# A change to a kernel

A Trainium2 kernel in raw Bass. Each change is traced through the code before it is run; then its result is given, and at the end why.

## The inputs

The reference program's inputs, by name, type and shape:

~~~text
x: float32 [100000, 64]
src: int32 [50000]
dst: int32 [50000]
edge_type_8: int32 [50000]
node_type_4: int32 [100000]
L0_gnn_k_lin: float32 [4, 64, 64]
L0_gnn_q_lin: float32 [4, 64, 64]
L0_gnn_v_lin: float32 [4, 64, 64]
L0_gnn_a_lin: float32 [4, 64, 64]
L0_gnn_rel_att: float32 [8, 64, 64]
L0_gnn_rel_msg: float32 [8, 64, 64]
L0_gnn_rel_pri: float32 [8]
L0_gnn_skip: float32 [4]
L1_gnn_proj_cosim: float32 [64, 64]
L1_gnn_W_ffn: float32 [64, 64]
L1_gnn_b_ffn: float32 [64]
L2_gnn_W0: float32 [64, 128]
L2_gnn_b0: float32 [128]
L2_gnn_W1: float32 [128, 64]
L2_gnn_b1: float32 [64]
L3_gnn_Wq: float32 [64, 64]
L3_gnn_bq: float32 [64]
L3_gnn_Wk: float32 [64, 64]
L3_gnn_bk: float32 [64]
L3_gnn_Wv: float32 [64, 64]
L3_gnn_bv: float32 [64]
L3_gnn_Wo: float32 [64, 64]
L3_gnn_bo: float32 [64]
L3_gnn_Wf: float32 [64, 64]
L3_gnn_bf: float32 [64]
L3_gnn_gamma: float32 [64]
L3_gnn_beta: float32 [64]
~~~

## The kernel

This version passes the check below. Parts that the changes do not touch are left out, as marked.

~~~python
from contextlib import ExitStack
import numpy as np
import concourse.bass as bass
from concourse import mybir
P = 128
D = 64
NODES = 100000
EDGES = 50000
GE = 512
TU = GE // P
U = 3
NG = -(-EDGES // (GE * U)) * U
EP = NG * GE
CH = EP // P
GN = 1024
RN = GN // P
NP = NG * GN
PADN = NODES
TW = 68
FAR = 8388608.0
BIG = 1.7e38
# ... lines 22 to 28 stand in the diff
BF16 = mybir.dt.bfloat16
ALU = mybir.AluOpType
ACT = mybir.ActivationFunctionType
AX = mybir.AxisListType.X
CONST_COLS = [("ident", 128), ("ones", 128), ("heads", 128), ("types", 4), ("rels", 4), ("less_rels", 4), ("eps", 1)]
WEIGHT_COLS = [
    ("q", 256), ("kv", 256), ("att", 256), ("msg", 256), ("pri", 4), ("a", 256), ("skip", 256),
    ("proj", 64), ("ffnT", 64), ("bffn", 1), ("bffn_row", 64),
    ("w0", 128), ("b0", 1), ("w1", 64), ("b1", 1), ("b1_row", 64),
    ("wq", 64), ("bq", 1), ("wk", 64), ("bk", 1), ("wv", 64), ("bv", 1),
# ... lines 39 to 49 left out
class Step:
# ... lines 51 to 54 left out
    def on(self):
        return not isinstance(self.n, int) or 0 <= self.n < NG
    def first(self):
        return isinstance(self.n, int) and self.n == 0
def run_groups(eng, body, u=U, tail=LAST):
    for n in range(NG + tail):
        body(Step(n, n // u, n % u, u))
def wait(eng, sem, value, passed=None):
    if isinstance(value, int) and value <= 0:
        return
    eng.wait_ge(sem, value)
    if passed is not None and not isinstance(value, int):
        eng.sem_inc(passed, 1)
class Chain:
    def __init__(self, eng, sem, step, per):
        self.eng, self.sem, self.base, self.per, self.i = eng, sem, step.n * per, per, 0
    def link(self, ins):
        self.i += 1
        assert self.i <= self.per
        ins.then_inc(self.sem, 1)
        self.eng.wait_ge(self.sem, self.base + self.i)
# ... lines 76 to 83 left out
class Norm:
# ... lines 85 to 120 left out
    def root(self, a, st, eps):
        a.wait_ge(self.summed, st.n + 1)
        a.activation(self.std[:, :], self.ss[:, :], ACT.Sqrt, bias=eps, scale=1.0 / D).then_inc(self.rooted, 1)
# ... lines 124 to 129 left out
class Small:
    def __init__(self, s, name, rows=RN):
# ... lines 132 to 145 left out
    def root(self, a, st, eps):
        a.wait_ge(self.summed, st.n + 1)
        wait(a, self.inverted, st.n)
        a.activation(self.std[:, :], self.ss[:, :], ACT.Sqrt, bias=eps, scale=1.0 / D).then_inc(self.rooted, 1)
# ... lines 150 to 152 left out
class Scope:
# ... lines 154 to 160 left out
    def sb(self, name, shape, dt=F32):
        return self.ctx.enter_context(self.nc.sbuf_tensor(f"{self.tag}_{name}", shape, dt))
    def ps(self, name, shape, dt=F32):
        return self.ctx.enter_context(self.nc.psum_tensor(f"{self.tag}_ps_{name}", shape, dt))
    def sem(self, name):
        self.used.append(self.nc.alloc_semaphore(f"{self.tag}_s_{name}"))
        return self.used[-1]
    def sems(self, name, n=U):
        return [self.sem(f"{name}{i}") for i in range(n)]
    def norm(self, name, rows):
        return Norm(self.sb, self.sem, f"{self.tag}_{name}", rows)
def edge_rows(table, at, width=D):
    return table[bass.ds(at, GE), :].rearrange("(u p) f -> p u f", p=P)
def node_rows(table, at):
    return table[bass.ds(at, GN), :].rearrange("(p j) f -> p j f", j=RN)
def over_parts(row, at, parts):
    return row[bass.ds(at, GE)].partition_broadcast(parts)
class Env:
    pass
def build(nc, x, node_type, src_idx, dst_idx, etype_row, dst_row, chunk_id, edge_id, consts, weights, out):
# ... lines 181 to 185 left out
    e.T0 = dram("t0", [NP, TW])
    e.XD = dram("xd", [EP, TW])
# ... lines 188 to 201 left out
    with ExitStack() as ctx:
        keep = Scope(nc, ctx, "keep")
        e.pe_passed, e.sp_passed, e.pool_passed = [keep.sem(f"{n}_passed") for n in ("pe", "sp", "pool")]
        e.cst = keep.sb("consts", [P, CONST_W])
        e.wts = keep.sb("weights", [P, WEIGHT_W])
        e.C = {n: e.cst[:, a:b] for n, (a, b) in CONST_AT.items()}
        e.W = {n: e.wts[:, a:b] for n, (a, b) in WEIGHT_AT.items()}
        e.relu_b = keep.sb("relu_b", [P, D])
        e.bq8 = keep.sb("bq8", [P, 1])
        e.bfo = keep.sb("bfo", [P, D])
        e.bfo_cent = keep.sb("bfo_cent", [P, D])
        e.bfo_beta = keep.sb("bfo_beta", [P, D])
# ... lines 214 to 219 stand in the diff
        e.scat_ptr = keep.sb("scat_ptr", [P, CH], I32)
        e.scat_out = keep.sb("scat_out", [P, CH], I32)
        e.ptr_pay = keep.sb("ptr_pay", [P, CH, 2])
        e.ptrs = keep.sb("ptrs", [P, CH, 2])
        e.has = keep.sb("has", [P, CH])
        e.gate = keep.sb("gate", [P, CH])
        e.idx1 = keep.sb("idx1", [P, CH], I32)
        e.idxsd = keep.sb("idxsd", [P, CH], I32)
        e.idx2 = keep.sb("idx2", [P, CH], I32)
        e.segc = keep.sb("segc", [P, CH])
        e.segn = keep.sb("segn", [P, CH])
        tables(nc, e, dst_row, chunk_id, edge_id, src_idx, dst_idx, node_type, consts, weights)
        dense(nc, e, NG)
        scores(nc, e)
        softmax(nc, e)
        attend(nc, e)
        difference(nc, e)
        propagate(nc, e)
# ... lines 238 to 244 stand in the diff
        dst = s.sb("dst", [P, CH], I32)
        prv = s.sb("prev", [P, CH], I32)
        nxt = s.sb("next", [P, CH], I32)
        eid = s.sb("eid", [P, CH])
        eid_major = s.sb("eid_major", [P, CH])
# ... lines 250 to 252 left out
        ends = s.sb("ends", [P, P])
        carry = s.sb("carry", [P, 1])
        sig = s.sb("sig", [P, 256])
        row_sum = s.sb("row_sum", [P, 1])
        b1_cent, left, wide, total = [s.sb(n, [P, D]) for n in ("b1_cent", "left", "wide", "total")]
# ... lines 258 to 266 stand in the diff
        loaded, chain, turned, carried, stored, back = [s.sem(n) for n in
# ... lines 268 to 275 stand in the diff
                pool.dma_start(e.gather0[:, :, 0:TU], src_idx).then_inc(idx_in, 16)
                pool.dma_start(e.gather0[:, :, TU:2 * TU], dst_idx).then_inc(idx_in, 16)
                pool.dma_start(eid_major[:, :], edge_id).then_inc(idx_in, 16)
                wait(pool, meta_done, 1, e.pool_passed)
                rows_of = lambda t: t.rearrange("(p j) -> p j", j=CH)
# ... lines 281 to 283 left out
                wait(pool, stored, 48, e.pool_passed)
# ... lines 285 to 289 left out
            def _(sp):
                chunks = lambda off: dst_row[off:off + EP].rearrange("(p j) -> p j", j=CH)
                sp.dma_start(e.wts[:, :], weights).then_inc(weights_in, 16)
                sp.dma_start(dst[:, :], chunks(1)).then_inc(loaded, 16)
                sp.dma_start(prv[:, :], chunks(0)).then_inc(loaded, 16)
# ... lines 295 to 322 stand in the diff
                    ins.then_inc(chain, 1)
                    v.wait_ge(chain, n[0])
                v.wait_ge(loaded, 80)
                link(v.tensor_tensor(e.segc[:, :], dst[:, :], prv[:, :], ALU.is_equal))
                link(v.tensor_tensor(e.segn[:, :], dst[:, :], nxt[:, :], ALU.is_equal))
# ... lines 328 to 342 left out
                for half in range(2):
                    link(v.tensor_copy(e.a_pair[half * D:(half + 1) * D, :, :], a_types[:, :, half, :]))
                    link(v.tensor_copy(e.msg_twice[:, :, half, :], e.W["msg"].rearrange("p (c m) -> p c m", c=4)))
# ... lines 346 to 353 left out
                link(v.tensor_tensor(e.bfo_beta[:, :], e.bfo[:, :], e.W["beta"], ALU.add))
                for to, w in ((e.W["wfx"][:, 0:D], e.W["wfx"][:, 0:D]), (e.W["wob"][:, 0:D], e.W["wob"][:, 0:D]),
                              (e.W["wf2"][:, 0:D], e.W["wf2"][:, 0:D]), (e.W["wf2"][:, P:P + D], e.W["wf2"][:, P:P + D]),
                              (e.bfo_cent[:, :], e.bfo[:, :])):
                    link(v.tensor_reduce(row_sum[:, :], w, AX, ALU.add))
                    link(v.tensor_scalar(row_sum[:, :], row_sum[:, :], 1.0 / D, None, ALU.mult))
                    link(v.tensor_scalar(to, w, row_sum[:, 0:1], None, ALU.subtract))
                link(v.tensor_copy(e.w1_pair[:, 0, :], e.W["w1"]))
                link(v.tensor_reduce(row_sum[:, :], e.W["w1"], AX, ALU.add))
                link(v.tensor_scalar(row_sum[:, :], row_sum[:, :], 1.0 / D, None, ALU.mult))
                link(v.tensor_scalar(e.w1_pair[:, 1, :], e.W["w1"], row_sum[:, 0:1], None, ALU.subtract))
                link(v.tensor_reduce(row_sum[:, :], e.W["b1_row"], AX, ALU.add))
# ... lines 366 to 373 stand in the diff
                        link(v.tensor_copy(piece[:, :], left[:, :]))
                        link(v.tensor_copy(wide[:, :], piece[:, :]))
                        link(v.tensor_tensor(left[:, :], left[:, :], wide[:, :], ALU.subtract))
# ... lines 377 to 392 stand in the diff
                v.tensor_copy(e.ptr_pay[:, :, 0], eid_major[:, :])
                v.tensor_copy(e.ptr_pay[:, :, 1], ps_major[2][:, :])
                link(v.tensor_copy(dstf[:, :, :], e.gather0[:, :, TU:2 * TU]))
                v.scalar_tensor_tensor(out=by_group(e.scat_out[:, :]), in0=by_group(ps_major[0][:, :]), scalar=FAR,
                                       in1=dstf[:, :, :], op0=ALU.mult, op1=ALU.add)
                link(v.tensor_scalar(by_group(tmp[:, :]), dstf[:, :, :], TW / 2.0, TW / 2.0 - 1.0, ALU.mult, ALU.add))
# ... lines 399 to 413 left out
class Dense:
    PARTS = 4
    ON_V = 4
    def __init__(self, s, e, first, count):
        self.s, self.e, self.first, self.count = s, e, first, count
        slots = lambda name, n=U: [s.sb(f"d{name}_{i}", [P, RN, D]) for i in range(n)]
        one = lambda name: s.sb(f"d{name}", [P, RN, D])
        self.xin, self.x2, self.c2, self.h2, self.x3, self.h3, self.x4 = [
# ... lines 422 to 427 left out
        self.ps_hid = [s.ps(f"dhid{half}", [P, GE]) for half in range(2)]
        self.ps_m, self.ps_h = s.ps("dm", [P, RN, 2, D]), s.ps("dh", [P, RN, 2, D])
        self.n2, self.n3, self.n4 = Small(s, "dn2"), Small(s, "dn3"), Small(s, "dn4")
        self.x_in, self.h2_out, self.h3_out, self.x4_out = [s.sems(n) for n in ("dxi", "dh2o", "dh3o", "dx4o")]
# ... lines 432 to 437 left out
        self.rows = lambda b: b.unsqueeze(1).broadcast_to([P, RN, D])
    def on(self, b):
        return 0 <= b.n < self.count
    def at(self, b):
        return (self.first + b.n) * GN
    def steps(self):
        return self.count + 4
    def sync(self, sp, st):
        if self.on(st):
            wait(sp, self.x2_done, st.n - (U - 1), self.e.sp_passed)
            sp.dma_start(self.xin[st.s][:, :, :], node_rows(self.e.x, self.at(st))).then_inc(self.x_in[st.s], 16)
        b = st.back(2)
        if self.on(b):
            wait(sp, self.h2_done, b.n + 1, self.e.sp_passed)
            sp.dma_start(node_rows(self.e.U2, self.at(b) + EP), self.h2[b.s][:, :, :]).then_inc(self.h2_out[b.s], 16)
        b = st.back(4)
        if self.on(b):
            wait(sp, self.h3_done, b.n + 1, self.e.sp_passed)
            wait(sp, self.h3_rows, b.n + 1, self.e.sp_passed)
            sp.dma_start(node_rows(self.e.U3, self.at(b) + EP), self.h3[b.s][:, :, :]).then_inc(self.h3_out[b.s], 16)
        b = st.back(6)
        if self.on(b):
            wait(sp, self.x4_done, b.n + 1, self.e.sp_passed)
            sp.dma_start(node_rows(self.e.out, self.at(b)), self.x4[b.s][:, :, :]).then_inc(self.x4_out[b.s], 16)
    def sync_end(self, sp):
        for sems in (self.h2_out, self.h3_out, self.x4_out):
            for i in range(U):
                wait(sp, sems[i], 16 * len(range(i, self.count, U)), self.e.sp_passed)
    def vector(self, v, st, part):
        e, d, f, f1, g = self.e, st, st.back(2), st.back(3), st.back(4)
        n2, n3, n4 = self.n2, self.n3, self.n4
        if part == 0:
            if self.on(f1):
                n3.recip(v, f1)
            if self.on(d):
                v.wait_ge(self.x_in[d.s], 16 * (d.k + 1))
                wait(v, self.x3_done, d.n - (U - 1))
                v.tensor_tensor(self.x2[d.s][:, :, :], self.xin[d.s][:, :, :], self.rows(e.relu_b[:, :]), ALU.add).then_inc(self.x2_done, 1)
            if self.on(f1):
                k = RN - self.ON_V
                v.wait_ge(n3.inverted, f1.n + 1)
                wait(v, self.h3_out[f1.s], 16 * f1.k)
                v.scalar_tensor_tensor(out=self.h3[f1.s][:, k:RN, :], in0=self.c3[f1.n % 2][:, k:RN, :], scalar=0.0,
                                       in1=n3.rstd[:, k:RN].unsqueeze(2).broadcast_to([P, RN - k, D]),
# ... lines 482 to 526 left out
    def scalar(self, a, st, part):
# ... lines 528 to 535 left out
        if part == 0:
# ... lines 537 to 540 left out
            if self.on(f1):
                scale_rows(self.n3, self.c3[f1.n % 2], self.h3, f1, self.h3_out, self.h3_done, RN - self.ON_V)
# ... lines 543 to 552 left out
        if part == 2:
# ... lines 554 to 556 left out
            if self.on(d1):
                for half in range(2):
                    a.wait_ge(self.hid_ready, 2 * d1.n + half + 1)
                    a.activation(self.hid[:, half, :], self.ps_hid[half][:, :], ACT.Relu, bias=e.W["b0"]).then_inc(self.hid_kept, 1)
            if self.on(d):
                self.n2.root(a, d, eps)
        if part == 3:
            if self.on(d):
                scale_rows(self.n2, self.c2[d.s], self.h2, d, self.h2_out, self.h2_done, RN)
            if self.on(f):
                self.n3.root(a, f, eps)
    def tensor(self, pe, st, part):
# ... lines 569 to 575 left out
        if part == 0:
            if self.on(m2):
# ... lines 578 to 580 left out
                for j in range(RN):
                    a, c = j % 2, j // 2
                    if j % 4 == 0:
                        pe.matmul(self.ps_m[:, j:j + 4, :, :], e.ones3[:, :], e.bias_m[:, :, :, :], start=True, stop=False,
# ... lines 585 to 598 left out
        if part == 2:
            if self.on(d):
                wait(pe, self.t2_kept, d.n + 1, passed)
                for half in range(2):
                    wait(pe, self.hid_kept, 2 * (d.n - 1) + half + 1, passed)
                    pe.matmul(self.ps_hid[half][:, :], e.W["w0"][64 * half:64 * half + 64, :],
                              self.h2t[64 * half:64 * half + 64, :], start=True, stop=True).then_inc(self.hid_ready, 1)
            if self.on(f):
# ... lines 607 to 609 left out
                for bank in range(2):
                    pe.matmul(self.ps_h[:, 4 * bank:4 * bank + 4, :, :], e.ones3[:, :], e.bias_h[:, :, :, :],
# ... lines 612 to 618 left out
def dense(nc, e, count):
    with ExitStack() as ctx:
        s = Scope(nc, ctx, "den")
        den = Dense(s, e, 0, count)
        ptr_out = s.sem("ptr_out")
        XU = 6
# ... lines 625 to 631 stand in the diff
        with nc.Block() as block:
# ... lines 633 to 638 stand in the diff
                                            oob_is_err=False).then_inc(ptr_out, 16)
                wait(pool, ptr_out, 16 * CH, e.pool_passed)
                for k, b in enumerate(early):
                    i = k % XU
                    wait(pool, xd_out[i], 16 * (k // XU), e.pool_passed)
                    for u in range(TU):
                        pool.indirect_dma_start(xd[i][:, u, :], None, e.T0,
                                                bass.IndirectOffsetOnAxis(ap=e.gather0[:, b, TU + u:TU + u + 1], axis=0),
                                                bounds_check=NP - 1, oob_is_err=False).then_inc(gathered[i], 16)
            @block.sync
# ... lines 649 to 654 stand in the diff
                        sp.dma_start(edge_rows(e.XD, early[k] * GE, TW), xd[i][:, :, :]).then_inc(xd_out[i], 16)
                den.sync_end(sp)
                for i in range(XU):
                    wait(sp, xd_out[i], 16 * len(range(i, len(early), XU)), e.sp_passed)
            @block.vector
# ... lines 660 to 673 left out
def scores(nc, e):
    with ExitStack() as ctx:
# ... lines 676 to 678 left out
        xg = [s.sb(f"xg{i}", [P, R, TW]) for i in range(U)]
# ... lines 680 to 683 left out
        et = [s.sb(f"et{i}", [P, GE], I32) for i in range(U)]
# ... lines 685 to 693 left out
        gathered, et_in, h_out, xd_in, v_out = [s.sems(n) for n in ("g", "et", "ho", "xd", "vo")]
        dst_in, xd_out = s.sems("di"), s.sems("xdo")
# ... lines 696 to 702 left out
        with nc.Block() as block:
            @block.gpsimd
            def _(pool):
                def body(st):
                    b = st
                    i = b.s
                    wait(pool, h_done, b.n - (U - 1), e.pool_passed)
                    wait(pool, ptr_c, b.n - (U - 1), e.pool_passed)
                    for u in range(TU):
                        pool.indirect_dma_start(xg[i][:, u, :], None, e.T0,
                                                bass.IndirectOffsetOnAxis(ap=e.gather0[:, b.n, u:u + 1], axis=0),
                                                bounds_check=NP - 1, oob_is_err=False).then_inc(gathered[i], 16)
                    if b.n in LATE:
                        wait(pool, type_kept, b.n - (U - 1), e.pool_passed)
                        wait(pool, xd_out[i], 16 * (late_of(b.n) - 1), e.pool_passed)
                        for u in range(TU):
                            pool.indirect_dma_start(xg[i][:, TU + u, :], None, e.T0,
                                                    bass.IndirectOffsetOnAxis(ap=e.gather0[:, b.n, TU + u:TU + u + 1], axis=0),
                                                    bounds_check=NP - 1, oob_is_err=False).then_inc(dst_in[i], 16)
                run_groups(pool, body, U, 0)
            @block.sync
            def _(sp):
                def body(st):
                    if st.on():
                        wait(sp, q_used, st.n - (U - 1), e.sp_passed)
                        sp.dma_start(et[st.s][:, :], over_parts(e.etype_row, st.n * GE, P)).then_inc(et_in[st.s], 16)
                        if st.n not in LATE:
                            wait(sp, h_done, st.n - (U - 1), e.sp_passed)
                            wait(sp, type_kept, st.n - (U - 1), e.sp_passed)
                            wait(sp, xd_out[st.s], 16 * late_of(st.n), e.sp_passed)
                            sp.dma_start(xg[st.s][:, TU:R, :], edge_rows(e.XD, st.n * GE, TW)).then_inc(xd_in[st.s], 16)
                    b = st.back(1)
                    if b.on() and b.n in LATE:
                        wait(sp, dst_in[b.s], 16 * TU * late_of(b.n), e.sp_passed)
                        sp.dma_start(edge_rows(e.XD, b.n * GE, TW), xg[b.s][:, TU:R, :]).then_inc(xd_out[b.s], 16)
                    if b.on():
                        wait(sp, h_done, b.n + 1, e.sp_passed)
                        sp.dma_start(edge_rows(e.U1, b.n * GE + EP), hid[b.s][:, 0:TU, :]).then_inc(h_out[b.s], 16)
                    b = st.back(3)
                    if b.on():
                        wait(sp, kv_kept, b.n + 1, e.sp_passed)
                        sp.dma_start(e.VT[:, bass.ds(b.n * GE, GE)], kv[b.s][D:P, :]).then_inc(v_out[b.s], 16)
                run_groups(sp, body, U, 3)
                for b in range(NB):
                    n = min(P, CH - b * P)
                    wait(sp, rows_kept, 2 * b + 2, e.sp_passed)
                    for to, rows in ((e.logit, lrows), (e.dtype_row, trows)):
                        sp.dma_start(to[b * P * P:(b * P + n) * P].rearrange("(r p) -> r p", p=P), rows[0:n, b, :]).then_inc(l_out, 16)
                wait(sp, l_out, 32 * NB, e.sp_passed)
                for sems in (h_out, v_out):
                    for i in range(U):
                        wait(sp, sems[i], 16 * (NG // U), e.sp_passed)
                for i in range(U):
                    wait(sp, xd_out[i], 16 * late_of(NG - U + i), e.sp_passed)
            @block.vector
            def _(v):
                def body(st):
# ... lines 760 to 788 left out
                    if st.on():
                        nrm.sumsq(v, st)
                        v.tensor_copy(e.ptrs[:, bass.ds(st.n * TU, TU), :], xg[st.s][:, 0:TU, TW - 2:TW]).then_inc(ptr_c, 1)
                        wait(v, hx_done, st.n)
                        c.put(v.tensor_tensor(onehot[:, :, :], e.C["types"].unsqueeze(1).broadcast_to([P, R, 4]),
# ... lines 794 to 806 left out
                run_groups(v, body, U, 3)
            @block.scalar
            def _(a):
                def body(st):
                    d, b, g = st.back(1), st.back(2), st.back(4)
                    def keep(side):
# ... lines 813 to 819 left out
                    if d.on():
                        keep(0)
                    if st.on():
                        nrm.square(a, st)
                        a.copy(tmajor[:, bass.ds(st.n * TU, TU)], xg[st.s][:, TU:R, D]).then_inc(type_kept, 1)
                    if d.on():
                        keep(1)
                    if g.on():
                        a.wait_ge(l_ready, g.n + 1)
                        a.copy(lmajor[:, bass.ds(g.n * TU, TU)], ps_l[:, :]).then_inc(l_kept, 1)
                    if st.on():
                        nrm.root(a, st, e.C["eps"])
                run_groups(a, body, U, 4)
# ... lines 833 to 838 left out
            def _(pe):
# ... lines 840 to 876 left out
                run_groups(pe, body, U, 4)
                wait(pe, l_kept, NG)
                wait(pe, type_kept, NG)
# ... lines 880 to 884 left out
def softmax(nc, e):
    with ExitStack() as ctx:
# ... lines 887 to 897 left out
        local, turned, row_done, back, alpha_done = [s.sem(n) for n in ("local", "turned", "row", "back", "alpha")]
        max_done = s.sem("maxd")
        with nc.Block() as block:
            @block.sync
            def _(sp):
                sp.dma_start(lg[:, :], e.logit.rearrange("(p j) -> p j", j=CH)).then_inc(loaded, 16)
                wait(sp, alpha_done, 1, e.sp_passed)
                sp.dma_start(e.alpha.rearrange("(p j) -> p j", j=CH), a1[:, :]).then_inc(stored, 16)
                wait(sp, stored, 16, e.sp_passed)
# ... lines 907 to 914 left out
            def _(pe):
                for i in range(4):
# ... lines 917 to 923 left out
                    row = carried[0:1, 0:P] if i % 2 == 0 else carried[0:1, 1:P + 1]
                    pe.matmul(ps_c[:, :], row, e.C["ones"][0:1, 0:1], start=True, stop=True).then_inc(back, 1)
# ... lines 926 to 928 left out
                def link(ins):
                    n[0] += 1
                    ins.then_inc(chain, 1)
                    v.wait_ge(chain, n[0])
# ... lines 933 to 990 left out
def attend(nc, e):
    with ExitStack() as ctx:
# ... lines 993 to 1007 left out
        v_in, et_in, al_in, same_in, dty_in, xd_in, h_out, xh_out = [
            s.sems(n) for n in ("v", "et", "al", "sa", "dt", "xd", "ho", "xho")]
        vx_done, m_ready, am_done, agg_done, aggx_done, y_ready, x1_kept, h_done, turned, kept = [
            s.sem(n) for n in ("vx", "mr", "am", "ag", "agx", "yr", "x1", "h", "tu", "kept")]
        with nc.Block() as block:
            @block.sync
            def _(sp):
                def body(st):
                    i, at = st.s, st.n * GE
                    if st.on():
                        wait(sp, vx_done, st.n - (U - 1), e.sp_passed)
                        for half in range(2):
                            sp.dma_start(vin[i][half * D:(half + 1) * D, :], e.VT[:, bass.ds(at, GE)]).then_inc(v_in[i], 16)
                        sp.dma_start(et[i][:, :], over_parts(e.etype_row, at, P)).then_inc(et_in[i], 16)
                    b = st.back(1)
                    if b.on():
                        wait(sp, aggx_done, b.n - (U - 1), e.sp_passed)
                        sp.dma_start(al[b.s][:, :], over_parts(e.alpha, b.n * GE, P)).then_inc(al_in[b.s], 16)
                        sp.dma_start(same[b.s][:, :], over_parts(e.same_prev, b.n * GE, P)).then_inc(same_in[b.s], 16)
                        sp.dma_start(dty[b.s][:, :], over_parts(e.dtype_row, b.n * GE, P)).then_inc(dty_in[b.s], 16)
                        wait(sp, y_ready, b.n - (U - 1), e.sp_passed)
                        sp.dma_start(xd[b.s][:, :, :], edge_rows(e.XD, b.n * GE, TW)).then_inc(xd_in[b.s], 16)
# ... lines 1030 to 1083 left out
            def _(a):
                def body(st):
# ... lines 1086 to 1099 left out
                    if t.on():
                        a.wait_ge(kept, t.n + 1)
                        a.dma_start(e.XH1[:, bass.ds(t.n * GE, GE)], xh[t.s][:, :]).then_inc(xh_out[t.s], 16)
# ... lines 1103 to 1111 left out
                for sems in (h_out, xh_out):
                    for i in range(U):
                        a.wait_ge(sems[i], 16 * (NG // U))
# ... lines 1115 to 1143 left out
def gather(pool, table, idx_all, gat, gathered, st, pos, rows, rest=None, rested=None):
# ... lines 1145 to 1153 left out
def difference(nc, e):
    with ExitStack() as ctx:
# ... lines 1156 to 1174 left out
        gathered, hd_in, same_in, sd_out = [s.sems(n) for n in ("g", "hd", "sa", "so")]
# ... lines 1176 to 1179 left out
        cleared, fin, tot_done, n_ready, gate_done, rooted, clip_done = [
            s.sem(n) for n in ("clr", "fin", "td", "nr", "gd", "rt", "cl")]
        pos = lambda st: st.n * -1 + (NG - 1)
        with nc.Block() as block:
            @block.gpsimd
            def _(pool):
                def body(st):
                    wait(pool, turned, st.n - (U - 1), e.pool_passed)
                    wait(pool, sq1, st.n - (U - 1), e.pool_passed)
                    gather(pool, e.U1, e.idx1, hs, gathered, st, pos(st), 2 * EP)
                run_groups(pool, body, U, 0)
            @block.sync
            def _(sp):
                def body(st):
                    if st.on():
                        i, at = st.s, pos(st) * GE
                        wait(sp, sd_done, st.n - (U - 1), e.sp_passed)
                        sp.dma_start(hd[i][:, :], e.XH1[0:D, bass.ds(at, GE)]).then_inc(hd_in[i], 16)
                        sp.dma_start(same[i][:, :], over_parts(e.same_next, at, D)).then_inc(same_in[i], 16)
                    b = st.back(4)
                    if b.on():
                        wait(sp, b_kept, b.n + 1, e.sp_passed)
                        sp.dma_start(edge_rows(e.SD, pos(b) * GE), sdr[b.s][:, :, :]).then_inc(sd_out[b.s], 16)
                run_groups(sp, body, U, 4)
                for i in range(U):
                    wait(sp, sd_out[i], 16 * (NG // U), e.sp_passed)
            @block.vector
            def _(v):
                v.memset(nacc[D:P, :, :], 0.0).then_inc(cleared, 1)
# ... lines 1209 to 1239 left out
                def link(ins):
                    n[0] += 1
                    ins.then_inc(fin, 1)
                    v.wait_ge(fin, n[0])
                v.wait_ge(sq1, NG)
                v.wait_ge(sq2, NG)
# ... lines 1246 to 1250 left out
                v.wait_ge(c_kept, NG)
# ... lines 1252 to 1256 left out
            def _(a):
                def body(st):
# ... lines 1259 to 1262 left out
                    if st.on():
                        a.wait_ge(gathered[st.s], 16 * TU * (st.k + 1))
                        wait(a, sq1, st.n)
                        a.activation(junk_s[:, :, :], hs[st.s][:, :, :], ACT.Square,
                                     accum_out=nacc[:, 0, bass.ds(st.n, 1)]).then_inc(sq1, 1)
# ... lines 1268 to 1271 left out
                    if st.on():
                        a.wait_ge(hb_done, st.n + 1)
                        wait(a, sq2, st.n)
                        a.activation(junk_d[:, :], hb[st.s][:, :], ACT.Square,
                                     accum_out=nacc[0:D, 1, bass.ds(st.n, 1)]).then_inc(sq2, 1)
                    if b.on():
                        a.wait_ge(c_ready, b.n + 1)
                        a.copy(e.gate[:, bass.ds(pos(b) * TU, TU)], ps_c[:, :]).then_inc(c_kept, 1)
                a.wait_ge(cleared, 1)
# ... lines 1281 to 1315 left out
def propagate(nc, e):
    with ExitStack() as ctx:
# ... lines 1318 to 1331 left out
        gathered, same_in, x1_in, x2_out, h2_out = [s.sems(n) for n in ("g", "sa", "x1", "x2", "h2")]
        gm_done, turned, agg_done, f_ready, relu_done, x2_done, x_ready, h_done = [
            s.sem(n) for n in ("gm", "tu", "ag", "fr", "rd", "xd", "xr", "hd")]
        with nc.Block() as block:
            @block.gpsimd
            def _(pool):
                def body(st):
                    wait(pool, gm_done, st.n - (U - 1), e.pool_passed)
                    gather(pool, e.SD, e.idxsd, gat, gathered, st, st.n, EP, rest, rested)
                run_groups(pool, body, U, 0)
            @block.sync
            def _(sp):
                def body(st):
                    b = st.back(1)
                    if b.on():
                        wait(sp, agg_done, b.n - (U - 1), e.sp_passed)
                        sp.dma_start(same[b.s][:, :], over_parts(e.same_prev, b.n * GE, D)).then_inc(same_in[b.s], 16)
                    b = st.back(3)
                    if b.on():
                        wait(sp, x2_done, b.n - (U - 1), e.sp_passed)
                        sp.dma_start(x1[b.s][:, :], e.XH1[D:P, bass.ds(b.n * GE, GE)]).then_inc(x1_in[b.s], 16)
                    b = st.back(5)
                    if b.on():
                        wait(sp, x2_done, b.n + 1, e.sp_passed)
                        sp.dma_start(e.X2T[:, bass.ds(b.n * GE, GE)], x2[b.s][:, :]).then_inc(x2_out[b.s], 16)
                run_groups(sp, body, U, 5)
                for i in range(U):
                    wait(sp, x2_out[i], 16 * (NG // U), e.sp_passed)
# ... lines 1360 to 1401 left out
            def _(a):
                def body(st):
                    b, g = st.back(3), st.back(6)
                    if g.on():
                        nrm.square(a, g)
                        nrm.root(a, g, e.C["eps"])
                    if b.on():
                        a.wait_ge(f_ready, b.n + 1)
                        wait(a, x2_done, b.n - (U - 1))
                        a.activation(ffn[b.s][:, :], ps_f[:, :], ACT.Relu, bias=e.W["bffn"][0:D, :]).then_inc(relu_done, 1)
                    if g.on():
                        a.wait_ge(h_done, g.n + 1)
                        a.dma_start(edge_rows(e.U2, g.n * GE), h2[g.s][:, :, :]).then_inc(h2_out[g.s], 16)
                run_groups(a, body, U, 6)
                for i in range(U):
                    a.wait_ge(h2_out[i], 16 * (NG // U))
            @block.tensor
            def _(pe):
                def body(st):
                    d, f, x = st.back(1), st.back(3), st.back(5)
                    if d.on():
                        i = d.s
                        wait(pe, gm_done, d.n + 1, e.pe_passed)
                        wait(pe, agg_done, d.n - (U - 1), e.pe_passed)
                        for u in range(TU):
                            m = pe.transpose(ps_t[i][:, u * P:(u + 1) * P], gm[i][:, u, :], e.C["ident"])
                        m.then_inc(turned, 1)
                    if f.on():
                        wait(pe, agg_done, f.n + 1, e.pe_passed)
                        wait(pe, relu_done, f.n, e.pe_passed)
                        pe.matmul(ps_f[:, :], e.W["ffnT"][0:D, :], agg[f.s][:, :], start=True, stop=True).then_inc(f_ready, 1)
                    if x.on():
                        wait(pe, x2_done, x.n + 1, e.pe_passed)
                        wait(pe, nrm.centered, x.n - (U - 1), e.pe_passed)
                        for u in range(TU):
                            m = pe.transpose(ps_x[x.s][:, u, :], x2[x.s][:, u * P:(u + 1) * P], e.C["ident"][0:D, 0:D])
                        m.then_inc(x_ready, 1)
                run_groups(pe, body, U, 5)
def mlp(nc, e):
    with ExitStack() as ctx:
# ... lines 1442 to 1459 left out
        gathered, own_in, same_in, x2_in, h_out, xh_out = [s.sems(n) for n in ("g", "own", "sa", "x2", "ho", "xo")]
# ... lines 1461 to 1463 left out
        with nc.Block() as block:
            @block.gpsimd
            def _(pool):
                def body(st):
                    wait(pool, t_ready, st.n - (U - 1), e.pool_passed)
                    gather(pool, e.U2, e.idx2, gat, gathered, st, st.n, EP + NP, rest, rested)
                run_groups(pool, body, U, 0)
            @block.sync
            def _(sp):
                def body(st):
                    if st.on():
                        i, at = st.s, st.n * GE
                        wait(sp, o_ready, st.n - (U - 1), e.sp_passed)
                        sp.dma_start(own[i][:, :, :], edge_rows(e.U2, at)).then_inc(own_in[i], 16)
                        wait(sp, agg_done, st.n - (U - 1), e.sp_passed)
                        sp.dma_start(same[i][:, :], over_parts(e.same_prev, at, D)).then_inc(same_in[i], 16)
                    b = st.back(2)
                    if b.on():
                        wait(sp, x3_done, b.n - (U - 1), e.sp_passed)
                        sp.dma_start(x2[b.s][:, :], e.X2T[:, bass.ds(b.n * GE, GE)]).then_inc(x2_in[b.s], 16)
# ... lines 1484 to 1528 left out
            def _(a):
                def body(st):
                    d, g, t = st.back(2), st.back(5), st.back(6)
                    if t.on():
                        a.dma_start(edge_rows(e.U3, t.n * GE), hx[t.s][:, :, 0:D]).then_inc(h_out[t.s], 16)
                    if d.on():
                        a.wait_ge(h1_ready, d.n + 1)
                        a.activation(hid[:, :], ps_1[:, :], ACT.Relu, bias=e.W["b0"]).then_inc(hid_done, 1)
                    if t.on():
                        a.wait_ge(hx_turned, t.n + 1)
                        wait(a, xh_out[t.s], 16 * t.k)
                        a.copy(xh[t.s][:, :], ps_h[:, :]).then_inc(kept, 1)
                    if g.on():
                        nrm.square(a, g)
                    if t.on():
                        a.wait_ge(kept, t.n + 1)
                        a.dma_start(e.XH3[:, bass.ds(t.n * GE, GE)], xh[t.s][:, :]).then_inc(xh_out[t.s], 16)
                    if g.on():
                        nrm.root(a, g, e.C["eps"])
                    if g.on():
                        a.wait_ge(h_done, g.n + 1)
                run_groups(a, body, U, 6)
                for sems in (h_out, xh_out):
                    for i in range(U):
                        a.wait_ge(sems[i], 16 * (NG // U))
# ... lines 1554 to 1591 left out
def heads(nc, e):
    with ExitStack() as ctx:
# ... lines 1594 to 1615 left out
        gathered, xl_in, same_in, x4_out = [s.sems(n) for n in ("g", "xl", "sa", "xo")]
# ... lines 1617 to 1621 left out
        with nc.Block() as block:
            @block.gpsimd
            def _(pool):
                def body(st):
                    if st.on():
                        wait(pool, turned, st.n - (U - 1), e.pool_passed)
                        gather(pool, e.U3, e.idx2, gat, gathered, st, pos(st), EP + NP)
                    b = st.back(5)
                    if b.on():
                        i = b.s
                        wait(pool, x4_done, b.n + 1, e.pool_passed)
                        for u in range(TU):
                            c = pos(b) * TU + u
                            pool.indirect_dma_start(e.out, bass.IndirectOffsetOnAxis(ap=e.scat_out[:, c:c + 1], axis=0),
                                                    x4[i][:, u, :], None, bounds_check=NP - 1,
                                                    oob_is_err=False).then_inc(x4_out[i], 16)
                run_groups(pool, body, U, 5)
                for i in range(U):
                    wait(pool, x4_out[i], 16 * TU * (NG // U), e.pool_passed)
            @block.sync
            def _(sp):
                def body(st):
                    if st.on():
                        i, at = st.s, pos(st) * GE
                        wait(sp, xb_done, st.n - (U - 1), e.sp_passed)
                        sp.dma_start(xl[i][:, :], e.XH3[:, bass.ds(at, GE)]).then_inc(xl_in[i], 16)
                        wait(sp, wv_done, st.n - (U - 1), e.sp_passed)
                        sp.dma_start(same[i][:, :], over_parts(e.same_next, at, P)).then_inc(same_in[i], 16)
# ... lines 1650 to 1717 left out
            def _(a):
                a.preload_act_table_set("natural_log_exp_and_others")
                def body(st):
# ... lines 1721 to 1729 left out
                    if c.on():
                        a.wait_ge(wv_done, c.n + 1)
                        a.activation(lnz[D:P, :], wv[c.s][D:P, :], ACT.Ln, bias=e.C["ones"][D:P, 0:1]).then_inc(lnz_done, 1)
                    if g.on():
                        a.wait_ge(nrm.summed, g.n + 1)
                        a.activation(nrm.std[:, :], nrm.ss[:, :], ACT.Ln, bias=e.C["eps"], scale=1.0 / D).then_inc(lnc, 1)
# ... lines 1736 to 1742 left out
                    if st.on():
                        a.wait_ge(q_ready, st.n + 1)
                        wait(a, prod_done, st.n - (U - 1))
                        a.activation(qt[st.s][:, :], ps_q[:, :], ACT.Identity, bias=e.bq8[0:D, :], scale=1.0 / 8.0).then_inc(q_kept, 1)
# ... lines 1747 to 1750 left out
                    if st.on():
                        a.wait_ge(v_ready, st.n + 1)
                        wait(a, wz_done, st.n - (U - 1))
                        a.activation(vt[st.s][:, :], ps_v[:, :], ACT.Identity, bias=e.W["bv"][0:D, :]).then_inc(v_kept, 1)
# ... lines 1755 to 1798 left out
    put("types", np.tile(np.arange(4, dtype=np.float32), (P, 1)))
# ... lines 1800 to 1805 left out
    def put(name, a, row=0, col=0):
# ... lines 1807 to 1813 left out
    for half in range(2):
# ... lines 1815 to 1827 left out
    for half in range(2):
# ... lines 1829 to 1834 left out
    put("b1_row", np.tile(np.asarray(i["L2_gnn_b1"])[None], (P, 1)))
# ... lines 1836 to 1841 left out
    for half in range(2):
# ... lines 1843 to 1880 left out
~~~

## The check

Each version is built for the chip and then run in the instruction-level simulator with its race detector on. The run must end, and the outputs must be finite and agree with the reference within bounds. A version can fail by a data race, a semaphore race, a deadlock, NaN or inf, wrong values, a read of memory that it has not written, or a refusal by the build. The simulator fills memory that was never written with NaN and refuses most reads of bytes that still belong to an earlier tile.

## Change 1, to the kernel above

~~~diff
--- before.py
+++ after.py
@@ -22,7 +22,7 @@
 EPS = 1e-5
 LAST = 2
 REST = 128
-EARLY = 56
+EARLY = 36
 LATE = [b for b in range(NG) if b * (NG - EARLY) // NG != (b + 1) * (NG - EARLY) // NG]
 F32 = mybir.dt.float32
 I32 = mybir.dt.int32
@@ -214,6 +214,7 @@
         e.a_pair = keep.sb("a_pair", [P, 2, D])
         e.msg_twice = keep.sb("msg_twice", [P, 4, 2, D])
         e.bias_h, e.bias_m = keep.sb("bias_h", [P, TU, 2, D], BF16), keep.sb("bias_m", [P, TU, 2, D], BF16)
+        e.types = keep.sb("types", [P, NG * RN], I32)
         e.ones3 = keep.sb("ones3", [P, P], BF16)
         e.w1_pair = keep.sb("w1_pair", [P, 2, D])
         e.gather0 = keep.sb("gather0", [P, NG, 2 * TU], I32)
@@ -238,7 +239,6 @@
         mlp(nc, e)
         heads(nc, e)
 def tables(nc, e, dst_row, chunk_id, edge_id, src_idx, dst_idx, node_type, consts, weights):
-    UT = 9
     NB = -(-CH // P)
     with ExitStack() as ctx:
         s = Scope(nc, ctx, "tab")
@@ -258,9 +258,6 @@
         piece = s.sb("piece", [P, D], BF16)
         blocks = s.sb("blocks", [P, 3, NB, P])
         dstf = s.sb("dstf", [P, NG, TU])
-        types = s.sb("types", [P, NG * RN], I32)
-        row = [s.sb(f"row{i}", [P, RN, TW]) for i in range(UT)]
-        xin = [s.sb(f"x{i}", [P, RN, D]) for i in range(UT)]
         pt = s.ps("pt", [P, P])
         pc = s.ps("pc", [P, 1])
         ps_major = [s.ps(f"major{i}", [P, CH]) for i in range(3)]
@@ -268,8 +265,7 @@
                                                         ("loaded", "chain", "turned", "carried", "stored", "back")]
         sig_e, weights_in, row_done, meta_done = s.sem("sig_e"), s.sem("weights_in"), s.sem("row_done"), s.sem("meta_done")
         local_done, idx_in, majored = s.sem("local_done"), s.sem("idx_in"), s.sem("majored")
-        x_in, copied, typed, row_out = s.sems("x_in", UT), s.sem("copied"), s.sem("typed"), s.sems("row_out", UT)
-        types_in, cleared = s.sem("types_in"), s.sem("cleared")
+        types_in = s.sem("types_in")
         with nc.Block() as block:
             @block.gpsimd
             def _(pool):
@@ -295,28 +291,14 @@
                 sp.dma_start(nxt[:, :], chunks(2)).then_inc(loaded, 16)
                 sp.dma_start(eid[:, :], chunk_id).then_inc(loaded, 16)
                 sp.dma_start(e.cst[:, :], consts).then_inc(loaded, 16)
-                sp.dma_start(types[:, :], node_type).then_inc(types_in, 16)
-                def body(st):
-                    if st.on():
-                        wait(sp, copied, st.n - (UT - 1), e.sp_passed)
-                        sp.dma_start(xin[st.s][:, :, :], node_rows(e.x, st.n * GN)).then_inc(x_in[st.s], 16)
-                run_groups(sp, body, UT, 0)
+                sp.dma_start(e.types[:, :], node_type).then_inc(types_in, 16)
+                wait(sp, types_in, 16, e.sp_passed)
             @block.scalar
             def _(act):
                 act.wait_ge(weights_in, 16)
                 act.activation(sig[0:D, :], e.W["skip"][0:D, :], ACT.Sigmoid).then_inc(sig_e, 1)
-                def body(st):
-                    if st.on():
-                        act.wait_ge(copied, st.n + 1)
-                        act.wait_ge(typed, st.n + 1)
-                        act.dma_start(node_rows(e.T0, st.n * GN), row[st.s][:, :, :]).then_inc(row_out[st.s], 16)
-                run_groups(act, body, UT, 0)
-                for i in range(UT):
-                    act.wait_ge(row_out[i], 16 * (NG // UT))
             @block.vector
             def _(v):
-                for i in range(UT):
-                    v.memset(row[i][:, :, :], 0.0).then_inc(cleared, 1)
                 n = [0]
                 def link(ins):
                     n[0] += 1
@@ -366,8 +348,7 @@
                 link(v.tensor_scalar(row_sum[:, :], row_sum[:, :], 1.0 / D, None, ALU.mult))
                 link(v.tensor_scalar(b1_cent[:, :], e.W["b1_row"], row_sum[:, 0:1], None, ALU.subtract))
                 link(v.memset(e.ones3[:, :], 1.0))
-                for to, half, bias in ((e.bias_h, 0, e.bfo_cent[:, :]), (e.bias_h, 1, e.bfo_beta[:, :]),
-                                       (e.bias_m, 0, e.W["b1_row"]), (e.bias_m, 1, b1_cent[:, :])):
+                def exact_thirds(to, half, bias):
                     link(v.tensor_copy(left[:, :], bias))
                     link(v.memset(total[:, :], 0.0))
                     for third in range(3):
@@ -377,16 +358,10 @@
                         link(v.scalar_tensor_tensor(out=total[:, :], in0=wide[:, :], scalar=e.C["ident"][:, third:third + 1],
                                                     in1=total[:, :], op0=ALU.mult, op1=ALU.add))
                     link(v.tensor_copy(to[:, :, half, :], total[:, :].unsqueeze(1).broadcast_to([P, TU, D])))
-                link(v.tensor_scalar(e.bq8[:, :], e.W["bq"], 1.0 / 8.0, None, ALU.mult))
-                v.wait_ge(cleared, UT)
-                v.wait_ge(types_in, 16)
-                def body(st):
-                    if st.on():
-                        v.wait_ge(x_in[st.s], 16 * (st.k + 1))
-                        wait(v, row_out[st.s], 16 * st.k)
-                        v.tensor_copy(row[st.s][:, :, 0:D], xin[st.s][:, :, :]).then_inc(copied, 1)
-                        v.tensor_copy(row[st.s][:, :, D], types[:, bass.ds(st.n * RN, RN)]).then_inc(typed, 1)
-                run_groups(v, body, UT, 0)
+                exact_thirds(e.bias_h, 0, e.bfo_cent[:, :])
+                exact_thirds(e.bias_h, 1, e.bfo_beta[:, :])
+                exact_thirds(e.bias_m, 0, e.W["b1_row"])
+                exact_thirds(e.bias_m, 1, b1_cent[:, :])
                 by_group = lambda t: t.rearrange("p (g u) -> p g u", u=TU)
                 v.wait_ge(idx_in, 48)
                 v.wait_ge(majored, 1)
@@ -625,7 +600,12 @@
         early = [b for b in range(NG) if b not in LATE]
         xd = [s.sb(f"xd{i}", [P, TU, TW]) for i in range(XU)]
         gathered, xd_out = s.sems("g", XU), s.sems("xdo", XU)
-        head = count * 66 // 99
+        UT = 14
+        row = [s.sb(f"row{i}", [P, RN, TW]) for i in range(UT)]
+        row_in, row_out, cleared, typed = s.sems("ri", UT), s.sems("ro", UT), s.sem("clr"), s.sem("typed")
+        def rows_at(n):
+            return range(0, UT) if n == 0 else range(min(NG, UT + 7 * (n - 1)), min(NG, UT + 7 * n))
+        head = count * 84 // 99
         def stored_at(n):
             m, of = n - head, count - head
             return range(len(early) * m // of, len(early) * (m + 1) // of) if 0 <= m < of else range(0)
@@ -633,6 +613,17 @@
             @block.gpsimd
             def _(pool):
                 pairs = e.T0.rearrange("n (a b) -> (n a) b", b=2)
+                for i in range(UT):
+                    pool.memset(row[i][:, :, D:TW], 0.0).then_inc(cleared, 1)
+                wait(pool, cleared, UT, e.pool_passed)
+                for n in range(NG):
+                    i = n % UT
+                    wait(pool, row_in[i], 16 * (n // UT + 1), e.pool_passed)
+                    pool.tensor_copy(row[i][:, :, D], e.types[:, n * RN:(n + 1) * RN]).then_inc(typed, 1)
+                    wait(pool, typed, n + 1, e.pool_passed)
+                    pool.dma_start(node_rows(e.T0, n * GN), row[i][:, :, :]).then_inc(row_out[i], 16)
+                for i in range(UT):
+                    wait(pool, row_out[i], 16 * len(range(i, NG, UT)), e.pool_passed)
                 for c in range(CH):
                     pool.indirect_dma_start(pairs, bass.IndirectOffsetOnAxis(ap=e.scat_ptr[:, c:c + 1], axis=0),
                                             e.ptr_pay[:, c, :], None, bounds_check=NP * TW // 2 - 1,
@@ -649,6 +640,9 @@
             def _(sp):
                 for n in range(count + 6):
                     den.sync(sp, den.step(n))
+                    for r in rows_at(n):
+                        wait(sp, row_out[r % UT], 16 * (r // UT), e.sp_passed)
+                        sp.dma_start(row[r % UT][:, :, 0:D], node_rows(e.x, r * GN)).then_inc(row_in[r % UT], 16)
                     for k in stored_at(n):
                         i = k % XU
                         wait(sp, gathered[i], 16 * TU * (k // XU + 1), e.sp_passed)
~~~

### Trace

1. The hunks, in order.
   - `EARLY` goes from 56 to 36, which alters `LATE`, `early`, and who fills `XD`.
   - `e.types` [128, 792] I32 joins the keep scope.
   - `UT = 9` leaves `tables`, with `types`, `row`, `xin`, `x_in`, `copied`, `typed`, `row_out`, `cleared`.
   - On sync, `types_in` now covers `e.types` and is waited on. The x loads go, as do the scalar engine's T0 stores and the vector memsets.
   - The bias loop becomes `exact_thirds` with four calls. The minus lines beneath also hold the `e.bq8` write and the vector row body.
   - `dense` gets 14 `row` buffers, `row_in`, `row_out`, `cleared`, `typed`, `rows_at`, and head 84.
   - Pool in `dense` gets memsets, the type copy, T0 stores and drains. Sync gets the x row loads.

2. Counts. EDGES / 1536 rounds up to 33, so NG = 99, CH = 396 and NP = 101376. `LATE` counts the steps of b*63//99 over 99 values, which is 63, so `early` has 36. With head 84, `of` is 15. At n = 84 the range is 0 to 36//15 = 2; at n = 98 it is 36*14//15 = 33 to 36. All 36 are stored once, and k runs through six slots, 0 to 35, in order. The final wait is `len(range(i, len(early), XU))` = 6 per slot. That matches.

3. Does every group of `XD` still get written before it is read? A group in `early` is gathered and stored in `dense`, and sync drains `xd_out` there. A group in `LATE` is gathered by `scores` on pool under `if b.n in LATE` and stored by sync after `wait(sp, dst_in[b.s], 16 * TU * late_of(b.n)...)`. Both branches test the same list. The body of `late_of` and the vector's waits on `xd_in` and `dst_in` are in lines left out.

4. `rows_at`: n = 0 gives rows 0..13, n = 1 gives 14..20, n = 7 gives 56..62, n = 12 gives 91..97, n = 13 gives min(99, 98)..99, that is row 98, and n = 14 gives nothing. Rows 0..98 are each loaded once.

5. Slot reuse. Row 14 uses slot 0: sync runs `wait(sp, row_out[r % UT], 16 * (r // UT)...)`, so value 16, reached by pool's store of row 0. Row 98 is slot 0 again and waits for 112, seven stores. Pool waits for `row_in[0]` at 16*(98//14 + 1) = 128, eight loads. Each semaphore has one DMA in flight: the next load needs the prior store, and the next store needs the next load. The Trainium skill says two DMAs sharing a semaphore may fill each other's count; that cannot occur here.

6. Bytes within a row. Sync writes columns 0:64, pool memsets 64:68, so the first 14 loads may overlap the memsets without touching the same bytes. Pool then waits `cleared` at 14 before its copies. Does the copy into column 64 for row 14 race with the store of row 0? The copy follows `row_in[0]` >= 32, whose load followed `row_out[0]` >= 16. The store waits `typed` >= n + 1, so the copy has completed. Columns 65..67 stay zero from the memset, all written.

7. Operands. `row[i][:, :, D]` is [128, 8] and `e.types[:, n*8:(n+1)*8]` is [128, 8]. Both are in SBUF, legal for GpSimd. It converts I32 to F32; the values are small type ids. The DMAs are F32 to F32. The x load has 256-byte runs.

8. Who writes `e.types`? Sync in `tables`, through `e.types[:, :], node_type`, followed by the wait on `types_in` at 16 in the same block, before the `dense` block begins.

9. T0 ordering. Pool drains every `row_out[i]` (8 for slot 0, 7 for the others), then scatters pointers into T0 and waits `ptr_out` at 6336, then gathers. Full-row stores cannot overwrite the scattered pointers.

10. Could there be a cycle? Pool depends on sync for `row_in`. Sync depends on pool for `row_out` of the row 14 back, whose load has already been issued; for `gathered` only from n = 84, after all rows are issued at n = 13; and on `den.sync`. The printed parts of `den` wait on compute engines, none on pool. At k = 6 pool waits for `xd_out[0]`, stored by sync at n = 86, after `gathered[0]`. No cycle shows.

11. Space. The rows take 14*8*68*4 = 30464 bytes per partition, `xd` 6528, and the types 3168. The seven sets of three printed slots take 43008. The rest of the `Dense` sum is left out and the total cannot be formed. `tables` loses 9*(2176 + 2048) + 3168 bytes.

12. The removed vector body took `cleared`, `types_in`, `x_in`, `row_out`, `copied` and `typed` with it. The sync and scalar waits on them go too, so no printed orphan wait remains. `exact_thirds` keeps the four (to, half, bias) triples in the same order, and every instruction inside is linked, so `left`, `wide`, `piece` and `total` are serialised.

13. Within the same removed block stands `link(v.tensor_scalar(e.bq8[:, :], e.W["bq"], 1.0 / 8.0, None, ALU.mult))`. Is it put back? The plus lines there are the four `exact_thirds` calls only, and no plus line in any hunk names `bq8`. The tensor is still allocated by `e.bq8 = keep.sb("bq8", [P, 1])`, and `heads` still reads it: `a.activation(qt[st.s][:, :], ps_q[:, :], ACT.Identity, bias=e.bq8[0:D, :], scale=1.0 / 8.0)`.

14. Could another line fill it? Among printed lines, the removed one is the only writer. A second writer in a left-out line would have been redundant before; none can be pointed to. The keep scope lives throughout, so no other tensor shares those bytes. At the first trip of `heads`, 64 partitions of bias are read without ever having been written, and they hold NaN. The Trainium skill gives ACTIVATE as func(scale * in + bias), so the bias goes into every element of `qt`, and these go on into the attention products.

15. Weighing. The row pipeline, the early/late split and the T0 order close. The missing `bq8` write is certain on every schedule and is met at the first query activation in `heads`. The root fault is a read of never-written memory; NaN is the nearest alternative label. The forecast is a failure by the unwritten read.

Verdict before the run: it reads memory that it has not written, or goes out of bounds (chance of passing: 4 in 100).

### Result

The version read memory that it had not written, or went out of bounds.

~~~text
RuntimeError: Attempt to read data for sbuf tensor keep_bq8 (id: 9) accessed memory that's uninitialized
~~~

## Trying a fix

Step 13 already found this fault: the message names `keep_bq8`, the tensor allocated by `e.bq8 = keep.sb("bq8", [P, 1])`, whose only printed writer went out with the removed vector block. The repair has to restore that one linked write in `tables`, after the weights have arrived, before `heads` reads it.

~~~diff
--- before.py
+++ after.py
@@ -363,4 +363,5 @@
                 exact_thirds(e.bias_m, 0, e.W["b1_row"])
                 exact_thirds(e.bias_m, 1, b1_cent[:, :])
+                link(v.tensor_scalar(e.bq8[:, :], e.W["bq"], 1.0 / 8.0, None, ALU.mult))
                 by_group = lambda t: t.rearrange("p (g u) -> p g u", u=TU)
                 v.wait_ge(idx_in, 48)
~~~

The restored write covers all 128 partitions of `bq8` at its old place in the vector order, so the read in `heads` finds the scaled bias. No space is added. The remaining risk is a second fault in the moved row pipeline that the first one hid; the run had already reached `heads`, so `dense` had run, though wrong values or a race reported later remain possible. Chance of passing: 88 in 100.

The patched version passed the check.

The pass confirms that the missing `bq8` write was the fault and that no second one lay behind it under this check; the patched version was not run on a chip. The patch cures: the write stands again after the four bias triples, its place before the change. It gives up nothing of the change. That the first run "had already reached `heads`" is likely, not shown: the message names no reading instruction.

## Why change 1 failed

The rule is the check's: the memory from which an activation takes its bias must be written before it is read. A kept allocation supplies no values. Before the change, the linked `tensor_scalar` in `tables` wrote all 128 partitions, and `tables` comes before `heads` in `build`.

The fault would be met on a chip too. The Trainium skill gives ACTIVATE as func(scale * in + bias), so whatever bytes stood in those 64 partitions would be added to every query (not run).

The trace in hindsight. The forecast was right. Step 13 decided it, by searching the added lines for `bq8` and finding the reader in `heads`; step 15 named the unwritten read ahead of NaN.

Step 10 is false in "stored by sync at n = 86": `stored_at(84)` is range(0, 2), so k = 0 is stored at n = 84, and n = 86 stores k = 4 to 6. Its no-cycle finding is not upset by this.

Steps 3, 10 and 11 leaned on left-out lines: the body of `late_of`, the rest of `Dense`, the space total. Step 14 had to assume that no left-out line writes `bq8`; the message confirms it. The patched version keeps the row pipeline, `EARLY = 36` and `head = count * 84 // 99` as the change wrote them, and its pass bears out the findings of steps 3 and 10 and shows that the space suffices.

To carry over. When a change removes lines, list every tensor that they write, and for each one that is still read find a writer that runs before the read. A setup line that stands between a deleted block and a rewritten loop is easily lost.
